# Router logits and rank counts put in one SBUF buffer, and a Pool memset placed after each indirect row DMA

A Trainium2 kernel in raw Bass, reviewed for correctness before it was run.

## The reference

~~~python
import numpy as np
import jax
import jax.numpy as jnp
def _softmax(x, axis=-1):
    return jax.nn.softmax(x, axis=axis)
def _gelu(x):
    return jax.nn.gelu(x, approximate=True)
def _silu(x):
    return jax.nn.silu(x)
def _sigmoid(x):
    return jax.nn.sigmoid(x)
def _layernorm(x, axis=-1, eps=1e-05):
    m = jnp.mean(x, axis=axis, keepdims=True)
    v = jnp.var(x, axis=axis, keepdims=True)
    return (x - m) / jnp.sqrt(v + eps)
def _scatter_add(tgt, idx, src, axis=0):
    return tgt.at[idx].add(src)
def _segment_sum(src, seg, n):
    return jax.ops.segment_sum(src, seg, n)
kernel_name = 'mk_macaron_d1_jaxref_r8_ad4abf'
def setup_inputs(seed: int=0):
    np.random.seed(seed)
    _w = jnp.asarray
    def _L0_attn_setup():
        import jax, jax.numpy as jnp
        import numpy as np
        B, N, D = (4, 512, 128)
        EPS = 1e-05
        key = jax.random.key(seed)
        kx, kq, kk, kv, ka, kg, ko = jax.random.split(key, 7)
        s = D ** (-0.5)
        return {'x': jax.random.normal(kx, (B, N, D), dtype=jnp.float32), 'gamma': jnp.ones((D,), dtype=jnp.float32), 'wq': jax.random.normal(kq, (D, D), dtype=jnp.float32) * s, 'wk': jax.random.normal(kk, (D, D), dtype=jnp.float32) * s, 'wv': jax.random.normal(kv, (D, D), dtype=jnp.float32) * s, 'wa': jax.random.normal(ka, (D, 2 * D), dtype=jnp.float32) * s, 'wg': jax.random.normal(kg, (D, D), dtype=jnp.float32) * s, 'wo': jax.random.normal(ko, (D, D), dtype=jnp.float32) * s}
    _L0_attn_in = _L0_attn_setup()
    def _L0_ffn_setup():
        import jax, jax.numpy as jnp
        import numpy as np
        B, S, D, E, H = (2, 128, 128, 16, 256)
        TOP_K = 2
        TEMP = 1.0
        key = jax.random.key(seed)
        ks = jax.random.split(key, 4)
        sc_d = 1.0 / np.sqrt(D)
        sc_h = 1.0 / np.sqrt(H)
        return {'x': jax.random.normal(ks[0], (B, S, D), dtype=jnp.float32), 'Wr': jax.random.normal(ks[1], (D, E), dtype=jnp.float32) * sc_d, 'br': jnp.zeros((E,), dtype=jnp.float32), 'W1': jax.random.normal(ks[2], (E, D, H), dtype=jnp.float32) * sc_d, 'b1': jnp.zeros((E, H), dtype=jnp.float32), 'W2': jax.random.normal(ks[3], (E, H, D), dtype=jnp.float32) * sc_h, 'b2': jnp.zeros((E, D), dtype=jnp.float32)}
    _L0_ffn_in = _L0_ffn_setup()
    _d = {'L0_attn_x': _L0_attn_in['x'], 'L0_attn_gamma': _L0_attn_in['gamma'], 'L0_attn_wq': _L0_attn_in['wq'], 'L0_attn_wk': _L0_attn_in['wk'], 'L0_attn_wv': _L0_attn_in['wv'], 'L0_attn_wa': _L0_attn_in['wa'], 'L0_attn_wg': _L0_attn_in['wg'], 'L0_attn_wo': _L0_attn_in['wo'], 'L0_ffn_Wr': _L0_ffn_in['Wr'], 'L0_ffn_br': _L0_ffn_in['br'], 'L0_ffn_W1': _L0_ffn_in['W1'], 'L0_ffn_b1': _L0_ffn_in['b1'], 'L0_ffn_W2': _L0_ffn_in['W2'], 'L0_ffn_b2': _L0_ffn_in['b2']}
    _x0 = _d['L0_attn_x']
    _d['L0_attn_x'] = jax.random.normal(jax.random.fold_in(jax.random.key(seed), 1), (32, 256, 128), dtype=_x0.dtype)
    del _x0
    return _d
def reference(L0_attn_x, L0_attn_gamma, L0_attn_wq, L0_attn_wk, L0_attn_wv, L0_attn_wa, L0_attn_wg, L0_attn_wo, L0_ffn_Wr, L0_ffn_br, L0_ffn_W1, L0_ffn_b1, L0_ffn_W2, L0_ffn_b2):
    def _L0_attn_ref(x, gamma, wq, wk, wv, wa, wg, wo):
        import jax, jax.numpy as jnp
        import numpy as np
        B, N, D = (4, 512, 128)
        EPS = 1e-05
        dim = x.shape[-1]
        inv_norm = jax.lax.rsqrt(jnp.sum(jnp.square(x), axis=-1, keepdims=True) + EPS)
        xn = inv_norm * x * gamma * dim ** 0.5
        q = xn @ wq
        k = xn @ wk
        v = xn @ wv
        a = xn @ wa
        g = xn @ wg
        a_real, a_imag = jnp.split(a, 2, axis=-1)
        a_complex = jax.lax.complex(a_real, a_imag)
        magnitude = jax.nn.sigmoid(jnp.abs(a_complex))
        phase = jnp.angle(a_complex)
        a_complex = jax.lax.complex(magnitude * jnp.cos(phase), magnitude * jnp.sin(phase))
        kv_ = (k * v).astype(a_complex.dtype)
        def binary_operator(e_i, e_j):
            a_i, kv_i = e_i
            a_j, kv_j = e_j
            return (a_j * a_i, a_j * kv_i + kv_j)
        _, y = jax.lax.associative_scan(binary_operator, (a_complex, kv_), axis=1)
        y = q * jnp.real(y)
        y = y * jax.nn.silu(g)
        return y @ wo
    def _L0_ffn_ref(x, Wr, br, W1, b1, W2, b2):
        import jax, jax.numpy as jnp
        import numpy as np
        B, S, D, E, H = (2, 128, 128, 16, 256)
        TOP_K = 2
        TEMP = 1.0
        token_shape = x.shape[:-1]
        d = x.shape[-1]
        xt = x.reshape(-1, d)
        T = xt.shape[0]
        logits = (xt @ Wr + br) / TEMP
        probs = jax.nn.softmax(logits, axis=-1)
        w, idx = jax.lax.top_k(probs, TOP_K)
        w = w / jnp.clip(jnp.sum(w, axis=-1, keepdims=True), 1e-09)
        comb = jnp.zeros((T, E), dtype=xt.dtype)
        comb = comb.at[jnp.arange(T)[:, None], idx].add(w)
        h = jax.nn.gelu(jnp.einsum('td,edh->teh', xt, W1) + b1, approximate=False)
        o = jnp.einsum('teh,eho->teo', h, W2) + b2
        y = jnp.einsum('teo,te->to', o, comb)
        y = xt + y
        return y.reshape(*token_shape, d)
    x = L0_attn_x
    x = x + 0.5 * _L0_ffn_ref(_layernorm(x, axis=-1), L0_ffn_Wr, L0_ffn_br, L0_ffn_W1, L0_ffn_b1, L0_ffn_W2, L0_ffn_b2)
    x = x + _L0_attn_ref(_layernorm(x, axis=-1), L0_attn_gamma, L0_attn_wq, L0_attn_wk, L0_attn_wv, L0_attn_wa, L0_attn_wg, L0_attn_wo)
    x = x + 0.5 * _L0_ffn_ref(_layernorm(x, axis=-1), L0_ffn_Wr, L0_ffn_br, L0_ffn_W1, L0_ffn_b1, L0_ffn_W2, L0_ffn_b2)
    return x
_drawn_inputs = setup_inputs
def setup_inputs(seed=0):
    import zlib
    import numpy as np
    out = dict(_drawn_inputs(seed))
    spreads = {'L0_attn_gamma': (1.0, 0.2),
     'L0_ffn_br': (0.0, 0.1),
     'L0_ffn_b1': (0.0, 0.1),
     'L0_ffn_b2': (0.0, 0.1)}
    factors = {}
    for name, (base, spread) in spreads.items():
        noise = np.random.default_rng([zlib.crc32(name.encode()), seed]).standard_normal(out[name].shape)
        drawn = base * np.exp(spread * noise) if base else spread * noise
        out[name] = jnp.asarray(drawn.astype(out[name].dtype))
    for name, factor in factors.items():
        out[name] = (out[name] * factor).astype(out[name].dtype)
    return out
~~~

## The kernel before

This version passed the check below.

Parts that the change does not touch are left out, as marked.

~~~python
import concourse.bass as bass
from concourse import mybir
from contextlib import ExitStack
P = 128
D = 128
B, N = 32, 256
E, H = 16, 256
G = 4
T = B * N // G // P
C = N // T
BG = B // G
NT = 2 * T + E
NP = NT // 2
SLOTS = 4
XBUF = 3
EPS = 1e-5
TINY = 1e-18
ORDER = [("N", (0, 0), None), ("R", 0, 0), ("K", 0, 0, 0), ("W", 0, 0), ("B0", 0, 0), ("N", (0, 1), None),
         ("P", 0, 0, 0), ("B", 0, 0, 0), ("R", 0, 1), ("B", 0, 0, 1), ("K", 0, 1, 0), ("W", 0, 1), ("B0", 0, 1),
         ("N", (0, 2), None), ("B", 0, 1, 0), ("N", (0, 3), None), ("R", 0, 2), ("E", 0, 0, 0, 0, 24),
         ("P", 0, 1, 0), ("G", 0, 0, 0, 4), ("K", 0, 2, 0), ("W", 0, 2), ("C", 0, 0, 0, 3), ("C", 0, 0, 3, 4),
         ("S", 0), ("B", 0, 1, 1), ("E", 0, 1, 0, 0, 24), ("N", None, 0), ("B0", 0, 2), ("R", 0, 3), ("P", 0, 2, 0),
         ("B", 0, 2, 0), ("T", 0), ("A0", 0), ("K", 0, 3, 0), ("W", 0, 3), ("B", 0, 2, 1), ("A", 0), ("I", 0),
         ("C", 0, 1, 0, 1), ("A1", 0), ("B0", 0, 3), ("G", 0, 1, 0, 2), ("C", 0, 1, 1, 2), ("E", 0, 2, 0, 0, 24),
         ("A2", 0), ("C", 0, 1, 2, 4), ("A3", 0), ("S", 1), ("C", 0, 2, 0, 1), ("N", (1, 0), 1), ("R", 1, 0),
         ("T", 1), ("A0", 1), ("P", 0, 3, 0), ("G", 0, 1, 2, 4), ("B", 0, 3, 0), ("C", 0, 2, 1, 2), ("K", 1, 0, 0),
         ("W", 1, 0), ("B", 0, 3, 1), ("G", 0, 2, 0, 4), ("A", 1), ("C", 0, 2, 2, 3), ("C", 0, 2, 3, 4), ("S", 2),
         ("I", 1), ("P", 1, 0, 0), ("A1", 1), ("E", 0, 3, 0, 0, 24), ("B0", 1, 0), ("G", 0, 3, 0, 4), ("A2", 1),
         ("B", 1, 0, 0), ("A3", 1), ("N", (1, 1), 2), ("R", 1, 1), ("B", 1, 0, 1), ("C", 0, 3, 0, 2), ("T", 2),
         ("A0", 2), ("K", 1, 1, 0), ("W", 1, 1), ("A", 2), ("C", 0, 3, 2, 3), ("P", 1, 1, 0), ("I", 2),
         ("C", 0, 3, 3, 4), ("S", 3), ("A1", 2), ("A2", 2), ("G", 1, 0, 0, 1), ("E", 1, 0, 0, 0, 24), ("A3", 2),
         ("N", (1, 2), 3), ("B0", 1, 1), ("R", 1, 2), ("T", 3), ("A0", 3), ("B", 1, 1, 0), ("G", 1, 0, 1, 4),
         ("K", 1, 2, 0), ("W", 1, 2), ("A", 3), ("C", 1, 0, 0, 2), ("I", 3), ("C", 1, 0, 2, 3), ("A1", 3), ("A2", 3),
         ("P", 1, 2, 0), ("C", 1, 0, 3, 4), ("G", 1, 1, 0, 4), ("B", 1, 1, 1), ("E", 1, 1, 0, 0, 24), ("P", 1, 3, 0),
         ("A3", 3), ("N", (1, 3), None), ("E", 1, 2, 0, 0, 4), ("B0", 1, 2), ("B", 1, 2, 0), ("R", 1, 3),
         ("E", 1, 2, 0, 4, 8), ("K", 1, 3, 0), ("E", 1, 2, 0, 8, 24), ("K", 1, 3, 1), ("W", 1, 3), ("B", 1, 2, 1),
         ("C", 1, 1, 0, 3), ("P", 1, 3, 1), ("C", 1, 1, 3, 4), ("E", 1, 3, 0, 0, 20), ("B0", 1, 3),
         ("G", 1, 2, 0, 4), ("E", 1, 3, 1, 0, 12), ("C", 1, 2, 0, 3), ("C", 1, 2, 3, 4), ("B", 1, 3, 0),
         ("B", 1, 3, 1), ("C", 1, 3, 0, 2), ("C", 1, 3, 2, 3), ("G", 1, 3, 0, 3), ("G", 1, 3, 3, 4),
         ("C", 1, 3, 3, 4)]
HALVED = ((1, 3),)
SLOT = {(f, g, 0): g for f in range(2) for g in range(G)}
SLOT.update({(f, g, 1): (g + 1) % G for f, g in HALVED})
TILES = {(f, g, h): (T * 3 // 4, T // 4)[h] if (f, g) in HALVED else T for f, g, h in SLOT}
def build(nc, x, gamma, wq, wk, wv, wa, wg, wo, wr, br, w1, b1, w2, b2, out):
    f32, bf16, i32, u32 = mybir.dt.float32, mybir.dt.bfloat16, mybir.dt.int32, mybir.dt.uint32
    ALU = mybir.AluOpType
    ACT = mybir.ActivationFunctionType
    AX = mybir.AxisListType
    ds = bass.ds
    add, sub, mult = ALU.add, ALU.subtract, ALU.mult
    x_v = x.rearrange("(g b) (c l) d -> g (b c) l d", g=G, l=T)
    out_v = out.rearrange("(g b) (c l) d -> g (b c) l d", g=G, l=T)
    rows_in = [nc.dram_tensor(f"rows_in{i}", (NT * P, D), f32, kind="Internal").ap() for i in range(G)]
    rows_out = [nc.dram_tensor(f"rows_out{i}", (NT * P, D), f32, kind="Internal").ap() for i in range(G)]
    up_weights = nc.dram_tensor("up_weights", (E, D, H + 2), f32, kind="Internal").ap()
    kind_no = {}
    turned = {}
    biases = {}
    routes, attended, projected = {}, {}, {}
    psum_before = {}
    pairs_by = {}
    pairs_at = {}
    ranks_by = {}
    gathers = []
    seen, last, pairs = {}, None, 0
    for st in ORDER:
        if st[0] == "E":
            pairs_at[st] = pairs
            pairs += st[5] - st[4]
            pairs_by[st[1:4]] = pairs
        if st[0] == "G" and st[1:3] not in gathers:
            gathers.append(st[1:3])
        ranks_by[st] = seen.get("K", 0)
        turned[st] = seen.get("B0", 0)
        biases[st] = seen.get("B", 0)
        routes[st] = seen.get("R", 0)
        attended[st], projected[st] = seen.get("A", 0), seen.get("A3", 0)
        kind_no[st] = seen.get(st[0], 0)
        seen[st[0]] = kind_no[st] + 1
        psum_before[st] = last
        if st[0] in ("R", "T", "A", "E", "A3"):
            last = st
    def rows_put(f, g, half):
        if half == 1:
            return XBUF + HALVED.index((f, g)), 16 * 2 * TILES[f, g, 1]
        rn = kind_no[("R", f, g)]
        return rn % XBUF, 16 * 2 * sum(TILES[st[1], st[2], 0] for st in kind_no if st[0] == "R"
                                       and kind_no[st] <= rn and kind_no[st] % XBUF == rn % XBUF)
    with ExitStack() as ctx:
        def sb(name, shape, dt):
            return ctx.enter_context(nc.sbuf_tensor(name, shape, dt))
        def sem(name):
            return ctx.enter_context(nc.semaphore(name))
        X = sb("X", [P, G, T, D], f32)
        XL = sb("XL", [P, XBUF, T, D], f32)
        WUP = sb("WUP", [P, SLOTS, 2, H + 2], f32)
        W2 = sb("W2", [P, E * H], f32)
        B2 = sb("B2", [P, 2, 4 * D], f32)
        CT = sb("CT", [P, 2 * P], f32)
        WA = sb("WA", [P, 6, D], f32)
        WO = sb("WO", [P, D], f32)
        WR = sb("WR", [P, E], f32)
        BR = sb("BR", [P, E], f32)
        GM = sb("GM", [P, 1], f32)
        GS = sb("GS", [P, 1], f32)
        ident = sb("ident", [P, P], f32)
        onesf = sb("onesf", [P, E], f32)
        before = sb("before", [P, P], bf16)
        ones = sb("ones", [P, P], bf16)
        iota_f = sb("iota_f", [P, NT], f32)
        keep = sb("keep", [P, E, T + 1], f32)
        IDX = sb("IDX", [P, G, T, 2], u32)
        WGT = sb("WGT", [P, G, 2, T], f32)
        TE2 = sb("TE2", [1, G, NP], i32)
        TE4 = sb("TE4", [1, G, NP // 2], i32)
        stats = sb("stats", [P, 2 * T, 6], f32)
        m2 = sb("m2", [P, 2 * T], f32)
        df = sb("df", [P, 2 * T], f32)
        var = sb("var", [P, 2 * T], f32)
        vh = sb("vh", [P, 2 * T], f32)
        rs = sb("rs", [P, 2 * T], f32)
        na = sb("na", [P, 2 * T], f32)
        nb = sb("nb", [P, 2 * T], f32)
        XT = sb("XT", [P, T * D], f32)
        LG = sb("LG", [P, T, E], f32)
        MX = sb("MX", [P, T, 8], f32)
        IX = sb("IX", [P, T, 8], u32)
        IXF = sb("IXF", [P, T, 2], f32)
        gap = sb("gap", [P, T], f32)
        gexp = sb("gexp", [P, T], f32)
        den = sb("den", [P, T], f32)
        mask = sb("mask", [P, T, E], bf16)
        cnt = sb("cnt", [P, E, T + 1], f32)
        off = sb("off", [P, E, T + 1], f32)
        nte = sb("nte", [P, E], f32)
        cum = sb("cum", [P, E], f32)
        basee = sb("basee", [P, E], f32)
        pos = sb("pos", [P, T, E], f32)
        rowf = sb("rowf", [P, T, 2], f32)
        tef = sb("tef", [1, NT], f32)
        tep = sb("tep", [1, NP], f32)
        xs = sb("xs", [P, 2, 4, D], f32)
        xsT = sb("xsT", [P, 2, 2 * P], f32)
        hidT = sb("hidT", [P, 2, 4 * P], f32)
        eo = sb("eo", [P, 2, 4, D], f32)
        got = sb("got", [P, T, 2, D], f32)
        kv = sb("kv", [P, T * P], f32)
        cr = sb("cr", [P, T, P], f32)
        ci = sb("ci", [P, T, P], f32)
        qg = sb("qg", [P, T * P], f32)
        S = sb("S", [P, 4 * T * P], f32)
        scratch = sb("scratch", [P, 512 + NT * E], f32)
        W = T * P
        tmp = [S[:, i * W:(i + 1) * W] for i in range(4)]
        XN = kv[:].rearrange("p (l d) -> p l d", l=T)
        def spans(buf, rows, count):
            return buf.rearrange("p (f j c) -> p f j c", f=rows, j=count)
        span2, span4 = spans(S[:, 0:2 * W], 4, T // 2), spans(S[:, 2 * W:3 * W], 4, T // 4)
        span8, span16 = spans(scratch[:, 0:1024], 4, T // 8), spans(XT[:, 0:4 * P], 4, 1)
        before2 = spans(S[:, 3 * W:4 * W], 2, T // 2)
        Y = XT[:, 0:4 * P].rearrange("p (f b c) -> p f b c", f=4, b=BG)
        zeros = kv[:]
        iota_i = S[:, 0:NT].bitcast(i32)
        ones_sq = S[:, 1024:1024 + P]
        comb = LG[:].rearrange("p t e -> p (t e)")
        hot = scratch[:, 0:512].rearrange("p (k t e) -> p k t e", k=2, t=T)
        sel = scratch[:, 512:1024].rearrange("p (k t e) -> p k t e", k=2, t=T)
        tcmp = scratch[0:1, 512:512 + NT * E].rearrange("p (t e) -> p t e", t=NT)
        ps = [ctx.enter_context(nc.psum_tensor(f"bank{i}", [P, 512], f32)) for i in range(8)]
        x_in = [sem(f"x_in{g}") for g in range(G)]
        zeroed = [sem(f"zeroed{i}") for i in range(G)]
        w_in, down_in, up_put = sem("w_in"), sem("down_in"), sem("up_put")
        bias_in, bias_clear = sem("bias_in"), sem("bias_clear")
        consts, zero_ready = sem("consts"), sem("zero_ready")
        comb_ready, ct_ps, ct_sb, bias_ps, biased = sem("comb_ready"), sem("ct_ps"), sem("ct_sb"), sem("bias_ps"), sem("biased")
        dve_chain, pool_chain = sem("dve_chain"), sem("pool_chain")
        rank_read, x_added, gs_ready = sem("rank_read"), sem("x_added"), sem("gs_ready")
        xl_ready, xt_ps, xt_sb, logits_ps = sem("xl_ready"), sem("xt_ps"), sem("xt_sb"), sem("logits_ps")
        gap_ready, gap_exp, mask_ready, rank_ps, rows_ready = (sem("gap_ready"), sem("gap_exp"), sem("mask_ready"),
                                                             sem("rank_ps"), sem("rows_ready"))
        experts_ready = sem("experts_ready")
        scattered = [sem(f"scattered{i}") for i in range(XBUF + len(HALVED))]
        logits_read = sem("logits_read")
        norm_ready, xn_ready_act = sem("norm_ready"), sem("xn_ready_act")
        xs_in = [sem(f"xs_in{i}") for i in range(2)]
        eo_out = [sem(f"eo_out{i}") for i in range(2)]
        up_in = [sem(f"up_in{i}") for i in range(SLOTS)]
        xsT_ps, xsT_sb, hid_ps, hid_sb = sem("xsT_ps"), sem("xsT_sb"), sem("hid_ps"), sem("hid_sb")
        eo_ps, eo_sb = sem("eo_ps"), sem("eo_sb")
        got_in = [sem(f"got_in{i}") for i in range(4)]
        combined = sem("combined")
        xn_ready, xnT_ps, xnT_sb = sem("xn_ready"), sem("xnT_ps"), sem("xnT_sb")
        proj_ps, proj_act, proj_dve = sem("proj_ps"), sem("proj_act"), sem("proj_dve")
        r2_ready, r_ready, log_ready, inv_ready = sem("r2_ready"), sem("r_ready"), sem("log_ready"), sem("inv_ready")
        m_ready = sem("m_ready")
        y_ready, wo_ps, stored = sem("y_ready"), sem("wo_ps"), sem("stored")
        block = ctx.enter_context(nc.Block())
        small_weights, down_weights, up_parts = 9 * 16, 2 * 16, 3 * 16
        @block.sync
        def _(sp):
            sp.dma_start(X[:, 0, :, :], x_v[0]).then_inc(x_in[0], 16)
            sp.dma_start(WR[:], wr).then_inc(w_in, 16)
            sp.dma_start(BR[:], br.partition_broadcast(P)).then_inc(w_in, 16)
            sp.dma_start(GM[:], gamma.rearrange("(d o) -> d o", o=1)).then_inc(w_in, 16)
            for i, w in enumerate((wq, wg, wk, wv)):
                sp.dma_start(WA[:, i, :], w).then_inc(w_in, 16)
            sp.dma_start(WA[:, 4:6, :], wa.rearrange("d (a c) -> d a c", a=2)).then_inc(w_in, 16)
            sp.dma_start(WO[:], wo).then_inc(w_in, 16)
            sp.dma_start(up_weights[:, :, 0:H], w1).then_inc(up_put, 16)
            for c in range(2):
                sp.dma_start(up_weights[:, :, H + c:H + c + 1],
                             b1[:, c * P:(c + 1) * P].rearrange("e (p o) -> e p o", o=1),
                             allow_slow_non_contiguous=True).then_inc(up_put, 16)
            sp.dma_start(X[:, 1, :, :], x_v[1]).then_inc(x_in[1], 16)
            sp.wait_ge(zero_ready, 1)
            for g in range(G):
                for i in range(NT // T):
                    sp.dma_start(rows_in[g][i * P * T:(i + 1) * P * T, :].rearrange("(p t) d -> p (t d)", p=P),
                                 zeros).then_inc(zeroed[g], 16)
                if g == 0:
                    for c in range(2):
                        sp.dma_start(W2[:].rearrange("h (e c o) -> h e c o", e=E, c=2)[:, :, c, :],
                                     w2.rearrange("e (c h) o -> c h e o", c=2)[c]).then_inc(down_in, 16)
                    sp.wait_ge(bias_clear, 1)
                    for t in range(8):
                        sp.dma_start(B2[t * E:(t + 1) * E, t // 4, t % 4 * D:(t % 4 + 1) * D], b2).then_inc(bias_in, 16)
                if g + 2 < G:
                    sp.dma_start(X[:, g + 2, :, :], x_v[g + 2]).then_inc(x_in[g + 2], 16)
            sp.wait_ge(up_put, up_parts)
            def experts(at, f, g, half, lo, hi):
                slot = SLOT[f, g, half]
                def load_rows(d, old=True):
                    if old:
                        sp.wait_ge(xsT_ps, at - 2 + d * 2)
                def load_weights(d, v, old=True):
                    words = sp.value_load(TE4[0:1, slot, ds(d + lo // 2, 1)], min_val=0, max_val=E ** 4 - 1)
                    for h in range(2):
                        u = 2 * v + h
                        if old:
                            sp.wait_ge(hid_sb, at + (h - 3) + d * 2)
                        for a in range(2):
                            e = (words // E ** (2 * h + a)) % E if 2 * h + a < 3 else words // E ** 3
                            sp.dma_start(WUP[:, u, a, :],
                                         up_weights[ds(e, 1), :, :].rearrange("o d h -> (o d) h")).then_inc(up_in[u], 16)
                def rows(d, v):
                    sp.dma_start(xs[:, v, :, :],
                                 rows_in[slot][ds((d + lo // 2) * 4 * P, 4 * P), :].rearrange("(q p) d -> p q d", p=P)).then_inc(xs_in[v], 16)
                sp.wait_ge(experts_ready, kind_no[("K", f, g, half)] + 1)
                load_weights(0, 0, at > 0)
                which, count = rows_put(f, g, half)
                sp.wait_ge(scattered[which], count)
                for d in range(2):
                    load_rows(d, at > 0)
                    rows(d, d)
                load_weights(1, 1, at > 0)
                if hi - lo > SLOTS:
                    with sp.Fori(1, (hi - lo) // SLOTS) as q:
                        for v in range(2):
                            load_rows(q * 2 + v)
                            rows(q * 2 + v, v)
                            load_weights(q * 2 + v, v)
            waiting = []
            for st in ORDER:
                if st[0] == "E":
                    experts(pairs_at[st], *st[1:])
                    for cn, g in waiting:
                        sp.wait_ge(combined, 4 * (cn + 1))
                        sp.dma_start(out_v[g], X[:, g, :, :]).then_inc(stored, 16)
                    waiting = []
                if st[0] == "C" and st[1] == 1 and st[4] == 4:
                    waiting.append((gathers.index(st[1:3]), st[2]))
            for cn, g in waiting:
                for i in range(4):
                    sp.wait_ge(combined, 4 * cn + i + 1)
                    quarter = slice(i * T // 4, (i + 1) * T // 4)
                    sp.dma_start(out_v[g][:, quarter, :], X[:, g, quarter, :]).then_inc(stored, 16)
            sp.wait_ge(stored, 16 * (G + 3 * len(waiting)))
            for u in range(2):
                sp.wait_ge(eo_out[u], 16 * (pairs // SLOTS))
        @block.gpsimd
        def _(pool):
            chain = [0]
            def link(ins):
                chain[0] += 1
                ins.then_inc(pool_chain, 1)
                pool.wait_ge(pool_chain, chain[0])
            pool.memset(zeros, 0.0).then_inc(zero_ready, 1)
            pool.memset(ones[:], 1.0)
            pool.memset(onesf[:], 1.0)
            link(pool.memset(ones_sq, 1.0))
            pool.affine_select(out=ident[:], in_=ones_sq, compare_op=ALU.is_equal, fill=0.0, base=0,
                               pattern=[[-1, P]], channel_multiplier=1)
            pool.affine_select(out=before[:], in_=ones_sq, compare_op=ALU.is_gt, fill=0.0, base=0,
                               pattern=[[1, P]], channel_multiplier=-1)
            link(pool.iota(iota_i, [[1, NT]], base=0, channel_multiplier=0))
            link(pool.memset(keep[:], 1.0))
            pool.memset(keep[:, :, 0:1], 0.0)
            pool.tensor_copy(iota_f[:], iota_i).then_inc(consts, 1)
            pool.memset(B2[:], 0.0).then_inc(bias_clear, 1)
            def scatter(n, f, g, half):
                slot, tiles = SLOT[f, g, half], TILES[f, g, half]
                b, (which, _) = kind_no[("R", f, g)] % XBUF, rows_put(f, g, half)
                pool.wait_ge(rows_ready, n + 1)
                pool.wait_ge(zeroed[slot], 16 * (NT // T))
                for j in range(T - tiles if half else 0, T if half else tiles):
                    for k in range(2):
                        pool.indirect_dma_start(rows_in[slot], bass.IndirectOffsetOnAxis(IDX[:, g, j, k:k + 1], 0),
                                                XL[:, b, j, :], None).then_inc(scattered[which], 16)
            def gather(n, f, g, lo, hi):
                half = lo * T // 4 // TILES[f, g, 0]
                rows = (2 * TILES[f, g, half] + E) * P
                for u in range(2):
                    pool.wait_ge(eo_out[u], 16 * (pairs_by[f, g, half] // SLOTS))
                for j in range(lo * T // 4, hi * T // 4):
                    if n > 0 and j % 4 == 0:
                        pool.wait_ge(combined, (n - 1) * 4 + j // 4 + 1)
                    for k in range(2):
                        pool.indirect_dma_start(got[:, j, k, :], None, rows_out[SLOT[f, g, half]][0:rows, :],
                                                bass.IndirectOffsetOnAxis(IDX[:, g, j, k:k + 1], 0)).then_inc(got_in[j // 4], 16)
            for st in ORDER:
                if st[0] == "P":
                    scatter(kind_no[("K",) + st[1:]], *st[1:])
                if st[0] == "G":
                    gather(gathers.index(st[1:3]), *st[1:])
        @block.scalar
        def _(act):
            def normalize(normed, g):
                act.wait_ge(norm_ready, normed)
                for j in range(T // 2, T):
                    ins = act.activation(XN[:, j, :], X[:, g, j, :], ACT.Identity,
                                         scale=rs[:, T + j:T + j + 1], bias=nb[:, T + j:T + j + 1])
                    if j % 4 == 3:
                        ins.then_inc(xn_ready_act, 1)
            def route(n):
                for i in range(4):
                    act.wait_ge(xt_ps, 4 * n + i + 1)
                    act.activation(XT[:, i * 512:(i + 1) * 512], ps[i][:], ACT.Copy).then_inc(xt_sb, 1)
            def weigh(n):
                act.wait_ge(gap_ready, n + 1)
                act.activation(gexp[:], gap[:], ACT.Exp).then_inc(gap_exp, 1)
            def turn_comb(n):
                if n > 0:
                    act.wait_ge(bias_ps, 4 * n)
                act.wait_ge(ct_ps, n + 1)
                act.activation(CT[:], ps[4][:, 0:2 * P], ACT.Copy).then_inc(ct_sb, 1)
            def experts(at, f, g, half, lo, hi):
                pairs = hi - lo
                def gelu(m, v, u):
                    act.wait_ge(hid_ps, at + m + 1)
                    for k in range(4):
                        ins = act.activation(hidT[:, v, k * P:(k + 1) * P], ps[2 + v][:, k * P:(k + 1) * P], ACT.Gelu,
                                             bias=WUP[:, u, k // 2, H + k % 2:H + k % 2 + 1])
                    ins.then_inc(hid_sb, 1)
                def move_eo(m, u, q=None):
                    act.wait_ge(eo_ps, at + m + 1)
                    if q is not None and u % 2 == 0:
                        act.wait_ge(eo_out[u // 2], 16 * (at // SLOTS + q))
                    act.activation(eo[:, u // 2, u % 2 * 2:u % 2 * 2 + 2, :].rearrange("p a b -> p (a b)"),
                                   ps[6 + u % 2][:, 0:256], ACT.Copy).then_inc(eo_sb, 1)
                def store(m, u):
                    act.wait_ge(eo_sb, at + m + 2)
                    act.dma_start(rows_out[SLOT[f, g, half]][ds((m + lo) * 2 * P, 4 * P), :].rearrange("(q p) d -> p q d", p=P),
                                  eo[:, u // 2, :, :]).then_inc(eo_out[u // 2], 16)
                def move_xsT(m, v):
                    act.wait_ge(xsT_ps, at + m + 1)
                    act.activation(xsT[:, v, :], ps[v][:, 0:256], ACT.Copy).then_inc(xsT_sb, 1)
                def step(m, u, q, static):
                    if not static or m < pairs:
                        gelu(m, u % 2, u)
                    if u % 2 == 1 and (not static or m >= 3):
                        store(m - 3, (u - 3) % SLOTS)
                    if not static or m + 2 < pairs:
                        move_xsT(m + 2, u % 2)
                    if not static or m >= 1:
                        late = q + (u - 1) // SLOTS
                        move_eo(m - 1, (u - 1) % SLOTS, late if not static or late + at > 0 else None)
                move_xsT(0, 0)
                move_xsT(1, 1)
                first = min(pairs, SLOTS if at else 2 * SLOTS)
                for m in range(first):
                    step(m, m % SLOTS, m // SLOTS, True)
                if first < pairs - SLOTS:
                    with act.Fori(first // SLOTS, pairs // SLOTS - 1) as q:
                        for u in range(SLOTS):
                            step(q * SLOTS + u, u, q, False)
                for m in range(max(first, pairs - SLOTS), pairs + 1):
                    step(m, m % SLOTS, m // SLOTS, True)
                store(pairs - 2, (pairs - 2) % SLOTS)
            def turn(n, routed):
                act.wait_ge(logits_ps, routed)
                for i in range(4):
                    act.wait_ge(xnT_ps, 4 * n + i + 1)
                    act.activation(XT[:, i * 512:(i + 1) * 512], ps[i][:], ACT.Copy, scale=GS[:, 0:1]).then_inc(xnT_sb, 1)
            def product(n, k):
                act.wait_ge(proj_ps, 24 * n + k + 1)
                return ps[(6 + k) % 8][:]
            def attention(n):
                for blk in range(4):
                    cols = slice(blk * 512, (blk + 1) * 512)
                    steps = slice(blk * 4, blk * 4 + 4)
                    for w, part in enumerate((cr, ci)):
                        there = product(n, 2 * blk + w)
                        act.activation(part[:, steps, :].rearrange("p a b -> p (a b)"), there, ACT.Copy)
                        act.activation(tmp[w][:, cols], there, ACT.Square).then_inc(proj_act, 1)
                for blk in range(4):
                    there = product(n, 8 + 2 * blk)
                    act.activation(kv[:, blk * 512:(blk + 1) * 512], there, ACT.Copy).then_inc(proj_act, 1)
                act.wait_ge(r2_ready, n + 1)
                act.activation(tmp[2], tmp[0], ACT.Sqrt).then_inc(r_ready, 1)
            def invert(n):
                act.wait_ge(r_ready, n + 1)
                act.activation(tmp[0], tmp[2], ACT.Ln).then_inc(log_ready, 1)
                act.wait_ge(log_ready, n + 1)
                act.activation(tmp[0], tmp[0], ACT.Exp, scale=-1.0).then_inc(inv_ready, 1)
            def gate(n):
                for blk in range(4):
                    cols = slice(blk * 512, (blk + 1) * 512)
                    act.activation(qg[:, cols], product(n, 17 + 2 * blk), ACT.Silu).then_inc(proj_act, 1)
                act.activation(tmp[1], tmp[2], ACT.Sigmoid).then_inc(m_ready, 1)
            act.wait_ge(w_in, small_weights)
            act.activation(GS[:], GM[:], ACT.Copy, scale=float(D) ** 0.5).then_inc(gs_ready, 1)
            act.wait_ge(gs_ready, 1)
            routed = normed = 0
            for st in ORDER:
                if st[0] == "N":
                    normed += 1
                if st[0] == "R":
                    route(kind_no[st])
                    routed += 1
                if st[0] == "W":
                    weigh(kind_no[st])
                if st[0] == "B0":
                    turn_comb(kind_no[st])
                if st[0] == "I":
                    invert(kind_no[st])
                if st[0] == "E":
                    experts(pairs_at[st], *st[1:])
                if st[0] == "T":
                    normalize(normed, st[1])
                    turn(kind_no[st], routed)
                if st[0] == "A":
                    attention(kind_no[st])
                if st[0] == "A1":
                    gate(kind_no[st])
        @block.tensor
        def _(pe):
            def free_banks(st):
                old = psum_before[st]
                if old is None:
                    return
                done = kind_no[old] + 1
                if st[0] == "R":
                    if ranks_by[st] > 0:
                        pe.wait_ge(rank_read, ranks_by[st])
                if st[0] != "E" and biases[st] > 0:
                    pe.wait_ge(biased, 2 * biases[st])
                if old[0] == "E":
                    pe.wait_ge(eo_sb, pairs_at[old] + old[5] - old[4])
                if old[0] == "A":
                    pe.wait_ge(proj_act, 16 * done)
                    pe.wait_ge(proj_dve, 8 * done)
                if old[0] == "A3" and st[0] != "E":
                    pe.wait_ge(x_added, 4 * done)
            def route(st, n):
                free_banks(st)
                if n == 0:
                    pe.wait_ge(consts, 1)
                if n == 0:
                    pe.wait_ge(w_in, small_weights)
                for i in range(5):
                    if i < 4:
                        pe.wait_ge(xl_ready, 4 * n + i + 1)
                        for j in range(4 * i, 4 * i + 4):
                            ins = pe.transpose(ps[i][:, j % 4 * P:(j % 4 + 1) * P], XL[:, n % XBUF, j, :], ident[:])
                        ins.then_inc(xt_ps, 1)
                    if i > 0:
                        pe.wait_ge(xt_sb, 4 * n + i)
                        for j in range(4 * i - 4, 4 * i):
                            ins = pe.matmul(ps[4][:, j * E:(j + 1) * E], XT[:, j * P:(j + 1) * P], WR[:], start=True, stop=True)
                ins.then_inc(logits_ps, 1)
            def rank(st, n):
                pe.wait_ge(mask_ready, n + 1)
                if biases[st] > 0:
                    pe.wait_ge(biased, 2 * biases[st])
                flat = mask[:].rearrange("p t e -> p (t e)")
                pe.matmul(ps[5][:, 0:T * E], before[:], flat, start=True, stop=True)
                pe.matmul(ps[5][:, T * E:2 * T * E], ones[:], flat, start=True, stop=True).then_inc(rank_ps, 1)
            def free_pair(st):
                pe.wait_ge(logits_read, routes[st])
                if ranks_by[st] > 0:
# ... lines 492 to 499 left out
            def turn_comb(st, n):
                pe.wait_ge(comb_ready, n + 1)
                free_pair(st)
                for h in range(2):
                    ins = pe.transpose(ps[4][:, h * P:(h + 1) * P], comb[:, h * P:(h + 1) * P], ident[:])
                ins.then_inc(ct_ps, 1)
            def put_bias(st, m, half):
# ... lines 507 to 630 left out
        def _(dve):
# ... lines 632 to 687 left out
            def route(n, f, g):
# ... lines 689 to 694 left out
                dve.wait_ge(logits_ps, n + 1)
                dve.tensor_tensor(LG[:], ps[4][:, 0:T * E].rearrange("p (t e) -> p t e", t=T),
                                  BR[:].unsqueeze(1).broadcast_to([P, T, E]), add).then_inc(logits_read, 1)
                dve.wait_ge(logits_read, n + 1)
                for j in range(T):
                    ins = dve.max(MX[:, j, :], LG[:, j, :])
                link(ins)
                dve.tensor_tensor(gap[:], MX[:, :, 1], MX[:, :, 0], sub).then_inc(gap_ready, 1)
                for j in range(T):
                    ins = dve.max_index(IX[:, j, :], MX[:, j, :], LG[:, j, :])
                link(ins)
                link(dve.tensor_copy(IXF[:], IX[:, :, 0:2]))
# ... lines 707 to 711 left out
            def rank(n, f, g, half):
                slot, tiles = SLOT[f, g, half], TILES[f, g, half]
                mine = slice(T - tiles if half else 0, T if half else tiles)
                link(dve.memset(cnt[:] if tiles < T else cnt[:, :, 0:1], 0.0))
                dve.wait_ge(rank_ps, kind_no[("R", f, g)] + 1)
                counts = ps[5][:, T * E:2 * T * E].rearrange("p (t e) -> p e t", t=T)
                link(dve.tensor_copy(cnt[:, :, 1 + mine.start:1 + mine.stop], counts[:, :, mine]))
                link(dve.tensor_tensor_scan(off[:].rearrange("p e t -> p (e t)"), keep[:].rearrange("p e t -> p (e t)"),
                                            cnt[:].rearrange("p e t -> p (e t)"), 0.0, mult, add))
                link(dve.tensor_scalar(nte[:], off[:, :, T:T + 1].rearrange("p e o -> p (e o)"), 1.0 / P, 127.0 / 256.0, mult, add))
                link(dve.tensor_scalar(nte[:], nte[:], 12582912.0, -12582912.0, add, add))
# ... lines 723 to 747 left out
            def weigh(n, g):
# ... lines 749 to 756 left out
                link(ins)
                dve.tensor_tensor(LG[:], hot[:, 0, :, :], hot[:, 1, :, :], add).then_inc(comb_ready, 1)
            def add_bias(m, g, half):
                for i in range(2):
# ... lines 761 to 893 left out
_INS = ["L0_attn_x", "L0_attn_gamma", "L0_attn_wq", "L0_attn_wk", "L0_attn_wv", "L0_attn_wa", "L0_attn_wg", "L0_attn_wo",
        "L0_ffn_Wr", "L0_ffn_br", "L0_ffn_W1", "L0_ffn_b1", "L0_ffn_W2", "L0_ffn_b2"]
def kernel(**inputs):
# ... lines 897 to 901 left out
    for name in _INS:
        a = np.ascontiguousarray(inputs[name])
        arrays["in_" + name] = a
        args.append(nc.dram_tensor("in_" + name, a.shape, mybir.dt.from_np(a.dtype), kind="ExternalInput").ap())
    args.append(nc.dram_tensor("out_0", (B, N, D), mybir.dt.float32, kind="ExternalOutput").ap())
# ... lines 907 to 909 left out
~~~

## The change

The change spaces out the indirect scatter and gather DMAs that the Pool queue issues. After each one, Pool clears a small dummy tile, `pause`, so that row descriptors reach the DMA engines at a gentler rate between the experts' weight and row loads. SBUF is nearly full, so the room for `pause` comes from letting the router logits `LG` and the rank counts `cnt` share one tile, `logits`. The two are live at different times, and all arithmetic stays as it was.

~~~diff
--- before.py
+++ after.py
@@ -122,17 +122,18 @@
         rs = sb("rs", [P, 2 * T], f32)
         na = sb("na", [P, 2 * T], f32)
         nb = sb("nb", [P, 2 * T], f32)
         XT = sb("XT", [P, T * D], f32)
-        LG = sb("LG", [P, T, E], f32)
+        logits = sb("logits", [P, E * (T + 1)], f32)
+        LG = logits[:, 0:T * E].rearrange("p (t e) -> p t e", t=T)
+        cnt = logits[:].rearrange("p (e t) -> p e t", e=E)
         MX = sb("MX", [P, T, 8], f32)
         IX = sb("IX", [P, T, 8], u32)
         IXF = sb("IXF", [P, T, 2], f32)
         gap = sb("gap", [P, T], f32)
         gexp = sb("gexp", [P, T], f32)
         den = sb("den", [P, T], f32)
         mask = sb("mask", [P, T, E], bf16)
-        cnt = sb("cnt", [P, E, T + 1], f32)
         off = sb("off", [P, E, T + 1], f32)
         nte = sb("nte", [P, E], f32)
         cum = sb("cum", [P, E], f32)
         basee = sb("basee", [P, E], f32)
@@ -162,12 +163,13 @@
         Y = XT[:, 0:4 * P].rearrange("p (f b c) -> p f b c", f=4, b=BG)
         zeros = kv[:]
         iota_i = S[:, 0:NT].bitcast(i32)
         ones_sq = S[:, 1024:1024 + P]
-        comb = LG[:].rearrange("p t e -> p (t e)")
+        comb = LG.rearrange("p t e -> p (t e)")
         hot = scratch[:, 0:512].rearrange("p (k t e) -> p k t e", k=2, t=T)
         sel = scratch[:, 512:1024].rearrange("p (k t e) -> p k t e", k=2, t=T)
         tcmp = scratch[0:1, 512:512 + NT * E].rearrange("p (t e) -> p t e", t=NT)
+        pause = sb("pause", [P, 272], f32)
         ps = [ctx.enter_context(nc.psum_tensor(f"bank{i}", [P, 512], f32)) for i in range(8)]
         x_in = [sem(f"x_in{g}") for g in range(G)]
         zeroed = [sem(f"zeroed{i}") for i in range(G)]
         w_in, down_in, up_put = sem("w_in"), sem("down_in"), sem("up_put")
@@ -306,8 +308,9 @@
                 for j in range(T - tiles if half else 0, T if half else tiles):
                     for k in range(2):
                         pool.indirect_dma_start(rows_in[slot], bass.IndirectOffsetOnAxis(IDX[:, g, j, k:k + 1], 0),
                                                 XL[:, b, j, :], None).then_inc(scattered[which], 16)
+                        pool.memset(pause[:], 0.0)
             def gather(n, f, g, lo, hi):
                 half = lo * T // 4 // TILES[f, g, 0]
                 rows = (2 * TILES[f, g, half] + E) * P
                 for u in range(2):
@@ -317,8 +320,9 @@
                         pool.wait_ge(combined, (n - 1) * 4 + j // 4 + 1)
                     for k in range(2):
                         pool.indirect_dma_start(got[:, j, k, :], None, rows_out[SLOT[f, g, half]][0:rows, :],
                                                 bass.IndirectOffsetOnAxis(IDX[:, g, j, k:k + 1], 0)).then_inc(got_in[j // 4], 16)
+                        pool.memset(pause[:], 0.0)
             for st in ORDER:
                 if st[0] == "P":
                     scatter(kind_no[("K",) + st[1:]], *st[1:])
                 if st[0] == "G":
~~~

## The check

The check is the build for the chip, then a run in the instruction-level simulator with its race detector on. The run must end, and the outputs must be finite and agree with the reference within bounds. The ways it can end:

A. it passes
B. a data race: two accesses to the same memory (SBUF, PSUM or DRAM) that nothing orders, a PSUM bank conflict among them
C. a semaphore race: a wait that different increments can meet, or an increment or clear that is not ordered with a wait and can change what the wait sees
D. deadlock or hang: instructions wait on each other for ever, whether the build finds the cycle, the simulator stops, or the run times out
E. NaN or inf turns up in an output or on the way
F. wrong values: finite, but they differ from the reference by more than the check allows
G. a read of memory that was never written or still holds another tile's data, or an access out of bounds
H. the build refuses the kernel: no space, an operand or instruction that the hardware rules do not allow, or a check of the builder such as low-precision accumulation
I. the chip stops the program with an error

## The review, before the run

**Shared buffer, lifetimes.** `LG` takes words 0..255 of `logits` as (t e). `cnt` takes all 272 words as (e t). Four stages touch them:
- R: DVE writes the logits, and `max` and `max_index` read them.
- K: DVE writes `cnt`, and the scan reads it.
- W: DVE writes the combine weights into `LG`.
- B0: PE transposes `comb`.

The alias is safe if no K falls between R's logits write and its last logits read, or between a W and its B0. Walking `ORDER` for all eight (f, g) gives R, K, W, B0, then the next R, every time. The halved group gives R(1,3), K(1,3,0), K(1,3,1), W(1,3), B0(1,3), with B0(1,2) before R(1,3). No K lands between a W and its B0.

**R to K.** The shown logits readers are `dve.max` and `dve.max_index`, each followed by `link(ins)`, so they have finished before the count memset. Later work uses `gap`, `MX`, `IXF` and `hot`, which have their own storage. The left-out DVE lines are unedited and appear to build `hot` and `mask` from `IXF`.

**K to W.** The scan into `off` is linked, so `cnt` is dead before W. W adds `hot[:, 0]` and `hot[:, 1]` into `LG`; it does not need the logits.

**W to B0 to next R.** PE waits `comb_ready` at `n + 1`. The next DVE write into the tile is R(n+1), behind the `dve.wait_ge(logits_ps, n + 1)` of its own `n`, one higher. PE raises that after B0(n) in its own in-order stream. The old code needed the same order, and K(n+1) comes after R(n+1).

**Stale contents.** `cnt` no longer keeps its zero column between calls, but every K rewrites it. With `tiles == T` it clears `cnt[:, :, 0:1]` and copies columns 1..16. With a half it clears `cnt[:]` first. The scan reads no leftover logits.

**Views.** 16*17 = 272 matches `(e t)`. `comb` is 256 contiguous words, so its two 128-column slices hold. Partition starts are unchanged.

**Space.** Summing the declared tiles gives 212,712 bytes per partition before. `LG` plus `cnt` was 1024 + 1088; `logits` plus `pause` is 1088 + 1088, so the total rises by 64 to 212,776. The Trainium skill's "SBUF — State Buffer" page leaves about 208 KiB, or 212,992 bytes. Rounding the two 4-byte tiles `GM` and `GS` to 32 bytes gives 212,832, which still fits. The margin is thin, and a small hidden reserve would matter.

**Semaphores.** The new memsets carry no increment and no wait. Counts on `scattered`, `got_in`, `pool_chain` and `zeroed` are as before. There are 256 added memsets in the scatters and 256 in the gathers, and none adds a dependency that could close a cycle.

**`pause` itself.** This deserves the least trust. Pool writes the same 272 words 512 times with no wait between writes. Nothing reads the tile and no other engine or DMA touches it, so the only conflict is write after write on one engine. The setup code guards such a pair: `link(pool.memset(keep[:], 1.0))` precedes the memset of column 0. A detector that demands a semaphore for every same-engine overlap would stop here.

Against that, the "GPSIMD Engine Reference" page of the Trainium skill warns about reading partitions another Q7 core wrote. Here each core rewrites only its own 16 partitions, in its own order, with the same zero. The same-engine hazard the skill describes is read after write. The guarded `keep` pair also carries a value that depends on order; `pause` does not.

**DMA operands.** The indirect DMAs read `IDX` and `XL` or write `got`. None overlaps `pause`, and a delayed issue loosens no wait that protects them.

**Numerics.** No value changes: same operations, same dtypes.

Chances: A 66%, B 22%, C 1%, D 1%, E 1%, F 2%, G 1%, H 5%, I 1%.
Forecast: A.

## The result

The version failed with a data race.

~~~text
RaceCondition: Single-core race (core 0)
WRITE(pause) without proper synchronization with prior op WRITE(pause) which is Pool instruction #18, but this WRITE is only synchronized with Pool instructions through #15.
Prior Instruction I-2392 :  PL Memset out=[dt.float32@pause_set:[[272, 128], [1, 272]]] mode=Const constant=0 
Current Instruction I-2396 :  PL Memset out=[dt.float32@pause_set:[[272, 128], [1, 272]]] mode=Const constant=0 
~~~

## The repair

A later version passed the same check. Against the failing version:

~~~diff
--- before.py
+++ after.py
@@ -162,19 +162,19 @@
         before2 = spans(S[:, 3 * W:4 * W], 2, T // 2)
         Y = XT[:, 0:4 * P].rearrange("p (f b c) -> p f b c", f=4, b=BG)
         zeros = kv[:]
         iota_i = S[:, 0:NT].bitcast(i32)
         ones_sq = S[:, 1024:1024 + P]
         comb = LG.rearrange("p t e -> p (t e)")
         hot = scratch[:, 0:512].rearrange("p (k t e) -> p k t e", k=2, t=T)
         sel = scratch[:, 512:1024].rearrange("p (k t e) -> p k t e", k=2, t=T)
         tcmp = scratch[0:1, 512:512 + NT * E].rearrange("p (t e) -> p t e", t=NT)
-        pause = sb("pause", [P, 272], f32)
+        pause = sb("pause", [P, 160], f32)
         ps = [ctx.enter_context(nc.psum_tensor(f"bank{i}", [P, 512], f32)) for i in range(8)]
         x_in = [sem(f"x_in{g}") for g in range(G)]
         zeroed = [sem(f"zeroed{i}") for i in range(G)]
         w_in, down_in, up_put = sem("w_in"), sem("down_in"), sem("up_put")
         bias_in, bias_clear = sem("bias_in"), sem("bias_clear")
         consts, zero_ready = sem("consts"), sem("zero_ready")
         comb_ready, ct_ps, ct_sb, bias_ps, biased = sem("comb_ready"), sem("ct_ps"), sem("ct_sb"), sem("bias_ps"), sem("biased")
         dve_chain, pool_chain = sem("dve_chain"), sem("pool_chain")
         rank_read, x_added, gs_ready = sem("rank_read"), sem("x_added"), sem("gs_ready")
@@ -303,31 +303,31 @@
             def scatter(n, f, g, half):
                 slot, tiles = SLOT[f, g, half], TILES[f, g, half]
                 b, (which, _) = kind_no[("R", f, g)] % XBUF, rows_put(f, g, half)
                 pool.wait_ge(rows_ready, n + 1)
                 pool.wait_ge(zeroed[slot], 16 * (NT // T))
                 for j in range(T - tiles if half else 0, T if half else tiles):
                     for k in range(2):
                         pool.indirect_dma_start(rows_in[slot], bass.IndirectOffsetOnAxis(IDX[:, g, j, k:k + 1], 0),
                                                 XL[:, b, j, :], None).then_inc(scattered[which], 16)
-                        pool.memset(pause[:], 0.0)
+                        link(pool.memset(pause[:, 0:160], 0.0))
             def gather(n, f, g, lo, hi):
                 half = lo * T // 4 // TILES[f, g, 0]
                 rows = (2 * TILES[f, g, half] + E) * P
                 for u in range(2):
                     pool.wait_ge(eo_out[u], 16 * (pairs_by[f, g, half] // SLOTS))
                 for j in range(lo * T // 4, hi * T // 4):
                     if n > 0 and j % 4 == 0:
                         pool.wait_ge(combined, (n - 1) * 4 + j // 4 + 1)
                     for k in range(2):
                         pool.indirect_dma_start(got[:, j, k, :], None, rows_out[SLOT[f, g, half]][0:rows, :],
                                                 bass.IndirectOffsetOnAxis(IDX[:, g, j, k:k + 1], 0)).then_inc(got_in[j // 4], 16)
-                        pool.memset(pause[:], 0.0)
+                        link(pool.memset(pause[:, 0:160], 0.0))
             for st in ORDER:
                 if st[0] == "P":
                     scatter(kind_no[("K",) + st[1:]], *st[1:])
                 if st[0] == "G":
                     gather(gathers.index(st[1:3]), *st[1:])
         @block.scalar
         def _(act):
             def normalize(normed, g):
                 act.wait_ge(norm_ready, normed)
~~~

## Which parts matter

Each of these was run through the same check:

- only the part of the repair at lines 171 to 171 (from `pause = sb("pause", [P, 272], f32)`) of the failing version: failed with a data race, as before
- only the part of the repair at lines 312 to 312 (from `pool.memset(pause[:], 0.0)`) of the failing version: failed with a data race, as before
- only the part of the repair at lines 324 to 324 (from `pool.memset(pause[:], 0.0)`) of the failing version: failed with a data race, as before
- the repair without its part at lines 171 to 171 (from `pause = sb("pause", [P, 272], f32)`) of the failing version: passed the check
- the repair without its part at lines 312 to 312 (from `pool.memset(pause[:], 0.0)`) of the failing version: failed with a data race, as before
- the repair without its part at lines 324 to 324 (from `pool.memset(pause[:], 0.0)`) of the failing version: failed with a data race, as before

## Why

Both new lines are the same statement, `pool.memset(pause[:], 0.0)`, once in `scatter` and once in `gather`. Each writes all 272 words of `pause` on 128 partitions, and neither increments a semaphore. Every later pause memset writes the same bytes again.

In the inner loop `for k in range(2):`, Pool issues an indirect DMA, then a pause memset, then the next DMA, then the next memset. The DMA increments `scattered[which]` or `got_in[j // 4]`, and Pool waits on neither of these in the code shown. The `pool.wait_ge` calls at the head of `scatter` and in `gather` concern other work: `rows_ready`, `zeroed`, `eo_out`, `combined`. No increment raised by a pause memset's own completion therefore stands between it and the next. Only issue order on Pool separates them, and the checker did not accept issue order alone as an ordering of these writes.

The message says this directly. Both named instructions are `PL Memset` on `pause_set`, with the same shape and the same constant. The second "is only synchronized with Pool instructions through #15", while the first is Pool instruction #18. The message gives no loop trip. In `ORDER` the first "P" comes before the first "G", which suggests the scatter.

The repair wraps both memsets in `link`. That helper does `ins.then_inc(pool_chain, 1)` and then `pool.wait_ge(pool_chain, chain[0])`, so Pool goes on only after the memset has completed. The setup code uses `link` three times. The loops add 256 memsets in the scatters and 256 in the gathers, so the chain ends at 515, with each wait equal to the number of increments so far. Each memset is then ordered before the next, whether the next belongs to a scatter or a gather. This is a real ordering in the program, not a way round the check. No value hangs on it, because every write is 0.0 and nothing reads `pause`.

The runs of parts decide which lines count:
- Linking only the scatter memset (line 312) still raced, because the gather memsets stayed unlinked.
- Linking only the gather memset (line 324) still raced, because the scatter memsets stayed unlinked.
- Shrinking `pause` to 160 words (line 171) alone still raced.
- The repair without the shrink passed, so the smallest working repair shown is the two `link` calls, run with their 160-word slice.

The size, and the slice `pause[:, 0:160]`, have nothing to do with the fault. Nor has the sharing of `logits` between `LG` and `cnt`: the repaired version keeps it and passes.

The evidence does not settle whether the memsets give the delay their name suggests, or what the linked waits cost in time. No timing is shown. Giving neighbouring memsets different tiles, or linking only some of the memsets within one loop, was not run.

## On a chip

Probably only the checker objects: every write stores the same zero and nothing reads `pause`, as the code shows. The Trainium skill's "GPSIMD Engine Reference" says each Q7 core serves its own 16 partitions of each instruction and goes on to the next when its share is done, and the hazard it warns of is a read of partitions that a different core wrote. That is an inference from the page and the code; nothing was run on a chip.

## The review in hindsight

The review found the place and named the cause but chose another letter. It said that `pause` "deserves the least trust", noted that Pool writes "the same 272 words 512 times with no wait between writes", and said that a detector demanding a semaphore for same-engine overlaps "would stop here". It then forecast A, with 22% on B.

The step that went wrong is the weight given to a true sentence, "The guarded `keep` pair also carries a value that depends on order; `pause` does not." This assumed, without checking, that the checker weighs the values written, or whether the silicon would do harm. This race detector objected to two writes of the same constant 0.

The code gave the precedent. `link(pool.memset(keep[:], 1.0))` stands directly before `pool.memset(keep[:, :, 0:1], 0.0)`, a write after a write on the same Pool engine. The other shown Pool setup instructions that touch earlier Pool output, the two `affine_select` calls and the `tensor_copy` from `iota_i`, also have a `link` in between. The unlinked memsets of `ones` and `onesf` go to separate tiles. The pause memsets were the one shown overlap between Pool compute instructions that broke this pattern.

The rest held: the lifetimes of `LG` and `cnt`, the space and the semaphore counts are all borne out by the repaired version, which keeps the shared buffer. The run without the shrink also passed, with `pause` declared at its full 272 words.

## What to carry to other kernels

In hand-synchronised code, a dummy or delay memset is still a write: when its target is reused, look for a wait or an explicit drain, before the next write, that shows the earlier write complete, even on one engine such as Pool, with equal values and no reader. This race detector reported exactly such a pair. When the same statement is added in several loops, check the ordering of every copy; here fixing either copy alone still failed. Judge what a checker will report separately from what the chip would suffer.
